# Linear-attention context (k^T v) computed as four 32-column quadrant matmuls per token tile, with a double-buffered kv and an in-place relu

A Trainium2 kernel in raw Bass, reviewed for correctness before it was run.

## The reference

~~~python
import numpy as np
import jax
import jax.numpy as jnp
def _softmax(x, axis=-1):
    return jax.nn.softmax(x, axis=axis)
def _gelu(x):
    return jax.nn.gelu(x, approximate=True)
def _silu(x):
    return jax.nn.silu(x)
def _sigmoid(x):
    return jax.nn.sigmoid(x)
def _layernorm(x, axis=-1, eps=1e-05):
    m = jnp.mean(x, axis=axis, keepdims=True)
    v = jnp.var(x, axis=axis, keepdims=True)
    return (x - m) / jnp.sqrt(v + eps)
def _scatter_add(tgt, idx, src, axis=0):
    return tgt.at[idx].add(src)
def _segment_sum(src, seg, n):
    return jax.ops.segment_sum(src, seg, n)
kernel_name = 'mk_conv_preact_d2_conv_nchw256_r2_c597e8'
def setup_inputs(seed: int=0):
    np.random.seed(seed)
    _w = jnp.asarray
    def _rec_inputs():
        import jax
        import jax.numpy as jnp
        _gk = jax.random.key(seed)
        x = -8.268e-05 + 0.9999 * jax.random.normal(jax.random.fold_in(_gk, 1), (4, 128, 112, 112), jnp.float32)
        return x
    x = _rec_inputs()
    def _L0_conv_setup():
        import jax, jax.numpy as jnp
        import numpy as np
        WIN = 8
        HEADS = 8
        LN_EPS = 1e-05
        key = jax.random.key(seed)
        ks = jax.random.split(key, 4)
        B, C, H, W = (4, 128, 112, 112)
        x = jax.random.normal(ks[0], (B, C, H, W), jnp.float32)
        ln_gamma = jnp.ones((C,), jnp.float32)
        ln_beta = jnp.zeros((C,), jnp.float32)
        s_in = float(np.sqrt(6.0 / (C + 3 * C)))
        w_qkv = jax.random.uniform(ks[1], (3 * C, C), jnp.float32, -s_in, s_in)
        b_qkv = jnp.zeros((3 * C,), jnp.float32)
        s_out = float(np.sqrt(6.0 / (C + C)))
        w_out = jax.random.uniform(ks[2], (C, C), jnp.float32, -s_out, s_out)
        b_out = jnp.zeros((C,), jnp.float32)
        return {'x': x, 'ln_gamma': ln_gamma, 'ln_beta': ln_beta, 'w_qkv': w_qkv, 'b_qkv': b_qkv, 'w_out': w_out, 'b_out': b_out}
    _L0_conv_all = _L0_conv_setup()
    _L0_conv_in = {k: v for k, v in _L0_conv_all.items() if k in ('ln_gamma', 'ln_beta', 'w_qkv', 'b_qkv', 'w_out', 'b_out')}
    del _L0_conv_all
    def _L1_conv_setup():
        import jax, jax.numpy as jnp
        import numpy as np
        B, C, H, W = (8, 128, 32, 32)
        NH = 8
        CM = 1024
        EPS = 1e-05
        def _repbn(x, g, b, m, v, alpha):
            bn = (x - m) * jax.lax.rsqrt(v + EPS) * g + b
            return bn + alpha * x
        key = jax.random.key(seed)
        ks = jax.random.split(key, 16)
        n = lambda k, s: jax.random.normal(k, s, dtype=jnp.float32) * 0.02
        return {'x': jax.random.normal(ks[0], (B, C, H, W), dtype=jnp.float32), 'Wqkv': n(ks[1], (C, 3 * C)), 'bqkv': n(ks[2], (3 * C,)), 'dw_w': n(ks[3], (C, 1, 3, 3)), 'dw_b': n(ks[4], (C,)), 'Wproj': n(ks[5], (C, C)), 'bproj': n(ks[6], (C,)), 'bn1_g': jnp.ones((C,), jnp.float32), 'bn1_b': jnp.zeros((C,), jnp.float32), 'bn1_m': n(ks[7], (C,)), 'bn1_v': jax.random.uniform(ks[8], (C,), dtype=jnp.float32) + 0.5, 'alpha1': jnp.ones((1,), jnp.float32), 'Wfc1': n(ks[9], (C, CM)), 'bfc1': n(ks[10], (CM,)), 'Wfc2': n(ks[11], (CM, C)), 'bfc2': n(ks[12], (C,)), 'bn2_g': jnp.ones((C,), jnp.float32), 'bn2_b': jnp.zeros((C,), jnp.float32), 'bn2_m': n(ks[13], (C,)), 'bn2_v': jax.random.uniform(ks[14], (C,), dtype=jnp.float32) + 0.5, 'alpha2': jnp.ones((1,), jnp.float32)}
    _L1_conv_all = _L1_conv_setup()
    _L1_conv_in = {k: v for k, v in _L1_conv_all.items() if k in ('Wqkv', 'bqkv', 'dw_w', 'dw_b', 'Wproj', 'bproj', 'bn1_g', 'bn1_b', 'bn1_m', 'bn1_v', 'alpha1', 'Wfc1', 'bfc1', 'Wfc2', 'bfc2', 'bn2_g', 'bn2_b', 'bn2_m', 'bn2_v', 'alpha2')}
    del _L1_conv_all
    return {'x': x, 'L0_conv_ln_gamma': _L0_conv_in['ln_gamma'], 'L0_conv_ln_beta': _L0_conv_in['ln_beta'], 'L0_conv_w_qkv': _L0_conv_in['w_qkv'], 'L0_conv_b_qkv': _L0_conv_in['b_qkv'], 'L0_conv_w_out': _L0_conv_in['w_out'], 'L0_conv_b_out': _L0_conv_in['b_out'], 'L1_conv_Wqkv': _L1_conv_in['Wqkv'], 'L1_conv_bqkv': _L1_conv_in['bqkv'], 'L1_conv_dw_w': _L1_conv_in['dw_w'], 'L1_conv_dw_b': _L1_conv_in['dw_b'], 'L1_conv_Wproj': _L1_conv_in['Wproj'], 'L1_conv_bproj': _L1_conv_in['bproj'], 'L1_conv_bn1_g': _L1_conv_in['bn1_g'], 'L1_conv_bn1_b': _L1_conv_in['bn1_b'], 'L1_conv_bn1_m': _L1_conv_in['bn1_m'], 'L1_conv_bn1_v': _L1_conv_in['bn1_v'], 'L1_conv_alpha1': _L1_conv_in['alpha1'], 'L1_conv_Wfc1': _L1_conv_in['Wfc1'], 'L1_conv_bfc1': _L1_conv_in['bfc1'], 'L1_conv_Wfc2': _L1_conv_in['Wfc2'], 'L1_conv_bfc2': _L1_conv_in['bfc2'], 'L1_conv_bn2_g': _L1_conv_in['bn2_g'], 'L1_conv_bn2_b': _L1_conv_in['bn2_b'], 'L1_conv_bn2_m': _L1_conv_in['bn2_m'], 'L1_conv_bn2_v': _L1_conv_in['bn2_v'], 'L1_conv_alpha2': _L1_conv_in['alpha2']}
def reference(x, L0_conv_ln_gamma, L0_conv_ln_beta, L0_conv_w_qkv, L0_conv_b_qkv, L0_conv_w_out, L0_conv_b_out, L1_conv_Wqkv, L1_conv_bqkv, L1_conv_dw_w, L1_conv_dw_b, L1_conv_Wproj, L1_conv_bproj, L1_conv_bn1_g, L1_conv_bn1_b, L1_conv_bn1_m, L1_conv_bn1_v, L1_conv_alpha1, L1_conv_Wfc1, L1_conv_bfc1, L1_conv_Wfc2, L1_conv_bfc2, L1_conv_bn2_g, L1_conv_bn2_b, L1_conv_bn2_m, L1_conv_bn2_v, L1_conv_alpha2):
    import jax
    import jax.numpy as jnp
    def _L0_conv_ref(x, ln_gamma, ln_beta, w_qkv, b_qkv, w_out, b_out):
        import jax, jax.numpy as jnp
        import numpy as np
        WIN = 8
        HEADS = 8
        LN_EPS = 1e-05
        B, C, H, W = x.shape
        w = WIN
        h = HEADS
        d = C // h
        T = w * w
        xb = jnp.transpose(x, (0, 2, 3, 1))
        win = xb.reshape(B, H // w, w, W // w, w, C)
        win = win.transpose(0, 1, 3, 2, 4, 5).reshape(-1, T, C)
        mu = jnp.mean(win, axis=-1, keepdims=True)
        var = jnp.var(win, axis=-1, keepdims=True)
        xn = (win - mu) * jax.lax.rsqrt(var + LN_EPS) * ln_gamma + ln_beta
        qkv = xn @ w_qkv.T + b_qkv
        q, k, v = jnp.split(qkv, 3, axis=-1)
        def to_heads(t):
            return t.reshape(t.shape[0], T, h, d).transpose(0, 2, 1, 3)
        q, k, v = (to_heads(q), to_heads(k), to_heads(v))
        scale = 1.0 / np.sqrt(d)
        scores = jnp.einsum('nhqd,nhkd->nhqk', q * scale, k)
        attn = jax.nn.softmax(scores, axis=-1)
        o = jnp.einsum('nhqk,nhkd->nhqd', attn, v)
        o = o.transpose(0, 2, 1, 3).reshape(-1, T, C)
        o = o @ w_out.T + b_out
        out = o.reshape(B, H // w, W // w, w, w, C)
        out = out.transpose(0, 1, 3, 2, 4, 5).reshape(B, H, W, C)
        return jnp.transpose(out, (0, 3, 1, 2))
    def _L1_conv_ref(x, Wqkv, bqkv, dw_w, dw_b, Wproj, bproj, bn1_g, bn1_b, bn1_m, bn1_v, alpha1, Wfc1, bfc1, Wfc2, bfc2, bn2_g, bn2_b, bn2_m, bn2_v, alpha2):
        import jax, jax.numpy as jnp
        import numpy as np
        B, C, H, W = (8, 128, 32, 32)
        NH = 8
        CM = 1024
        EPS = 1e-05
        def _repbn(x, g, b, m, v, alpha):
            bn = (x - m) * jax.lax.rsqrt(v + EPS) * g + b
            return bn + alpha * x
        b, c, h, w = x.shape
        n = h * w
        hd = c // NH
        scale = hd ** (-0.5)
        t = x.reshape(b, c, n).transpose(0, 2, 1)
        qkv = (t @ Wqkv + bqkv).reshape(b, n, 3, NH, hd).transpose(2, 0, 3, 1, 4)
        q, k, v = (qkv[0], qkv[1], qkv[2])
        q = jax.nn.relu(q) * scale
        k = jax.nn.relu(k)
        ctx = jnp.einsum('bhnd,bhne->bhde', k, v)
        out = jnp.einsum('bhnd,bhde->bhne', q, ctx)
        out = out.transpose(0, 2, 1, 3).reshape(b, n, c)
        img = out.transpose(0, 2, 1).reshape(b, c, h, w)
        img = jax.lax.conv_general_dilated(img, dw_w, (1, 1), 'SAME', feature_group_count=c)
        img = img + dw_b[None, :, None, None]
        out = img.reshape(b, c, n).transpose(0, 2, 1)
        out = out @ Wproj + bproj
        t = _repbn(t + out, bn1_g, bn1_b, bn1_m, bn1_v, alpha1)
        ff = jax.nn.gelu(t @ Wfc1 + bfc1, approximate=False) @ Wfc2 + bfc2
        t = _repbn(t + ff, bn2_g, bn2_b, bn2_m, bn2_v, alpha2)
        return t.transpose(0, 2, 1).reshape(b, c, h, w)
    def _gn(v, G=32, eps=1e-05):
        B_, C_, H_, W_ = v.shape
        g = v.reshape(B_, G, C_ // G, H_, W_)
        m = jnp.mean(g, axis=(2, 3, 4), keepdims=True)
        s = jnp.var(g, axis=(2, 3, 4), keepdims=True)
        return ((g - m) / jnp.sqrt(s + eps)).reshape(v.shape)
    def _ln_c(v, eps=1e-06):
        m = jnp.mean(v, axis=1, keepdims=True)
        s = jnp.var(v, axis=1, keepdims=True)
        return (v - m) / jnp.sqrt(s + eps)
    def _ln_t(v, eps=1e-05):
        m = jnp.mean(v, axis=-1, keepdims=True)
        s = jnp.var(v, axis=-1, keepdims=True)
        return (v - m) / jnp.sqrt(s + eps)
    def _to_tokens(v):
        B_, C_, H_, W_ = v.shape
        return v.reshape(B_, C_, H_ * W_).transpose(0, 2, 1)
    def _from_tokens(t, like):
        B_, C_, H_, W_ = like.shape
        return t.transpose(0, 2, 1).reshape(B_, C_, H_, W_)
    x = x + _L0_conv_ref(_gn(x), L0_conv_ln_gamma, L0_conv_ln_beta, L0_conv_w_qkv, L0_conv_b_qkv, L0_conv_w_out, L0_conv_b_out)
    x = x + _L1_conv_ref(_gn(x), L1_conv_Wqkv, L1_conv_bqkv, L1_conv_dw_w, L1_conv_dw_b, L1_conv_Wproj, L1_conv_bproj, L1_conv_bn1_g, L1_conv_bn1_b, L1_conv_bn1_m, L1_conv_bn1_v, L1_conv_alpha1, L1_conv_Wfc1, L1_conv_bfc1, L1_conv_Wfc2, L1_conv_bfc2, L1_conv_bn2_g, L1_conv_bn2_b, L1_conv_bn2_m, L1_conv_bn2_v, L1_conv_alpha2)
    return x
_drawn_inputs = setup_inputs
def setup_inputs(seed=0):
    import zlib
    import numpy as np
    out = dict(_drawn_inputs(seed))
    spreads = {'L0_conv_ln_gamma': (1.0, 0.6),
     'L0_conv_ln_beta': (0.0, 0.1),
     'L0_conv_b_qkv': (0.0, 0.1),
     'L0_conv_b_out': (0.0, 0.1),
     'L1_conv_bn1_g': (1.0, 0.2),
     'L1_conv_bn1_b': (0.0, 0.1),
     'L1_conv_bn2_g': (1.0, 0.2),
     'L1_conv_bn2_b': (0.0, 0.398)}
    factors = {'L1_conv_dw_b': 8.0,
     'L1_conv_bproj': 3.263,
     'L1_conv_bn1_m': 6.448,
     'L1_conv_bfc1': 8.0,
     'L1_conv_bfc2': 7.736,
     'L1_conv_bn2_m': 8.0}
    for name, (base, spread) in spreads.items():
        noise = np.random.default_rng([zlib.crc32(name.encode()), seed]).standard_normal(out[name].shape)
        drawn = base * np.exp(spread * noise) if base else spread * noise
        out[name] = jnp.asarray(drawn.astype(out[name].dtype))
    for name, factor in factors.items():
        out[name] = (out[name] * factor).astype(out[name].dtype)
    return out
~~~

## The kernel before

This version passed the check below.

Parts that the change does not touch are left out, as marked.

~~~python
from contextlib import ExitStack
import numpy as np
import concourse.bass as bass
from concourse import mybir
F32 = mybir.dt.float32
BF16 = mybir.dt.bfloat16
F32R = mybir.dt.float32r
ALU = mybir.AluOpType
ACT = mybir.ActivationFunctionType
AX = mybir.AxisListType
P = 128
NIMG, C, H, W = 4, 128, 112, 112
HW = H * W
WIN, NH, HD = 8, 8, 16
STRIP_ROWS = WIN
STRIPS = H // STRIP_ROWS
STRIP = STRIP_ROWS * W
GROUP_PAIRS = (4, 3)
GROUP_FIRST = (0, 4)
GROUPS = 2 * STRIPS
NG = NIMG * GROUPS
QUADS = 4
VCOLS = 2 * (HD + 1)
BLOCK_ROWS = 4
BLOCK = BLOCK_ROWS * W
BLOCKS = H // BLOCK_ROWS
NB = NIMG * BLOCKS
CM = 1024
NF = CM // P
QUADS_D = BLOCKS // 4
GN_STRIP = 12
GN_LEAD = 3
SPLIT_J = (0, 2, 3, 5)
NS = len(SPLIT_J)
WHOLE_J = tuple(j for j in range(NF) if j not in SPLIT_J)
FC1_BANKS = 4
FC2_LAG = 4
CTX_LAG = 2
QW = W + 2
RING = 4 * BLOCK_ROWS + 2
KV_CHUNKS = ((0, 2), (2, 2), (4, 2), (6, 1))
TAPS = [(dy, dx) for dy in range(3) for dx in range(3)]
NTAP = len(TAPS)
GN_EPS, LN_EPS, BN_EPS = 1e-5, 1e-5, 1e-5
VEC = ["gamma", "beta", "bq", "bk", "bout", "dwb", "bproj", "g1", "b1", "m1", "v1", "a1", "bfc2",
       "g2", "b2", "m2", "v2", "a2", "mask_lo", "mask_hi", "bv", "blq"]
NVEC = len(VEC)
WMATS = ["wq", "wk", "wv", "wout", "lwq", "lwk", "lwv", "wproj"]
CMATS = ["ident", "gmat", "cmask", "bias_lk", "bias_lv"]
def build(nc, x_d, vec_d, fc1b_d, dw_d, wm_d, cm_d, w1_d, w2_d, sel_d, out_d):
    with ExitStack() as ctx:
        def sb(name, shape, dt=F32, stack=ctx):
            return stack.enter_context(nc.sbuf_tensor(name, shape, dt))
        def sem(name):
            return ctx.enter_context(nc.semaphore(name))
        x1_d = nc.dram_tensor("x1", (NIMG, C, HW), F32, kind="Internal").ap()
        ximg = sb("ximg", [P, HW])
        vec = sb("vec", [P, NVEC])
        fc1b = sb("fc1b", [P, NF])
        dw = sb("dw", [P, 9])
        wm = sb("wm", [P, len(WMATS), P])
        cm = sb("cm", [P, len(CMATS), P])
        w1s = [sb(f"w1_{n}", [P, CM], F32R) for n in ("hi", "lo")]
        w2 = sb("w2", [P, NF, P])
# ... lines 65 to 74 left out
        gmv = sb("gmv", [P, 2, 2])
        gdev = sb("gdev", [P, 2])
        gvar = sb("gvar", [P, 2])
        gc = sb("gc", [P, 2, NIMG, 2])
        ctxm = sb("ctxm", [P, P])
        gpar = sb("gpar", [P, NIMG, 2])
        def v(name, n=1):
            k = VEC.index(name)
            return vec[:, k:k + n]
        def wmat(name):
            return wm[:, WMATS.index(name), :]
        def cmat(name):
            return cm[:, CMATS.index(name), :]
        PAR = ["bq_s", "bk_lo", "bk_hi", "s1", "B1", "cb", "s2", "B2", "r1", "r2", "K1", "K2"]
        def par_(name):
            k = PAR.index(name)
            return par[:, k:k + 1]
        stack_s = ExitStack()
        w1f = sb("w1f", [P, CM], F32, stack_s)
        sel_f = sb("sel_f", [P, 4 * P], F32, stack_s)
        stack_s.close()
        tfull = sb("tfull", [P, 2, STRIP])
        tsth = sb("tsth", [P, 2, STRIP], F32R)
        tstl = sb("tstl", [P, 2, STRIP], F32R)
        kv = sb("kv", [P, 4, 2, 2, P])
        krel = sb("krel", [P, 4, 2, P])
        stack_b = ExitStack()
        xs = sb("xs", [P, STRIP], F32, stack_b)
        sel16 = sb("sel16", [P, 4, P], BF16, stack_b)
        vx = sb("vx", [P, 2, 8, QUADS, VCOLS], F32, stack_b)
        qs = sb("qs", [P, 2, 8, 64], F32, stack_b)
        mx = sb("mx", [P, 2, P], BF16, stack_b)
        xg = sb("xg", [P, 2, 512], F32, stack_b)
        lnst = sb("lnst", [P, 2, 4, 6], F32, stack_b)
        lnmv = sb("lnmv", [P, 2, 4, 2], F32, stack_b)
        lnve = sb("lnve", [P, 2, 4], F32, stack_b)
        lnrs = sb("lnrs", [P, 2, 4], F32, stack_b)
        xc = sb("xc", [P, 2, 512], F32, stack_b)
        xn = sb("xn", [P, 2, 512], F32, stack_b)
        xns = [sb(f"xn_{n}", [P, 2, 512], F32R, stack_b) for n in ("hi", "lo")]
        kx = sb("kx", [P, 2, 8, 2, 64], F32, stack_b)
        q16 = sb("q16", [P, 2, 8, 64], BF16, stack_b)
        k16 = sb("k16", [P, 2, 8, 2, 64], BF16, stack_b)
        mt16 = sb("mt16", [P, 2, P], BF16, stack_b)
        prob = sb("prob", [P, QUADS, 8, 64], F32, stack_b)
        rden = sb("rden", [P, 2, 4, 8], F32, stack_b)
        oh = sb("oh", [P, 2, 512], F32, stack_b)
        ot = sb("ot", [P, 2, 512], F32, stack_b)
        ob = sb("ob", [P, 2, 512], F32, stack_b)
        stack_b.close()
# ... lines 125 to 144 left out
        bank = [ctx.enter_context(nc.psum_tensor(f"bank{n}", [P, 512], F32)) for n in range(8)]
# ... lines 146 to 242 left out
        NCONST = 5 + QUADS
# ... lines 244 to 250 left out
        def group_loop(eng, step, prologue, epilogue):
            prologue()
            def strip(i, s):
                for gg in range(2):
                    def near(k, g=(i * STRIPS + s) * 2 + gg if isinstance(s, int) else None):
                        return g is None or 0 <= g + k < NG
                    step((i * STRIPS + s) * 2 + gg, i, s, gg, near)
# ... lines 258 to 272 left out
        def block_loop(eng, step):
            def four(i, h):
                for u in range(4):
                    def near(k, b=i * BLOCKS + h * 4 + u if isinstance(h, int) else None):
                        return b is None or 0 <= b + k < NB
                    def at(k):
# ... lines 279 to 303 left out
        def _(sp):
            for dst, src in ((vec, vec_d), (fc1b, fc1b_d), (dw, dw_d), (wm, wm_d), (cm, cm_d)):
                sp.dma_start(dst[:], src).then_inc(consts_loaded, 16)
            for j in range(QUADS):
                sp.dma_start(sel_f[32 * j:32 * j + 32, :], sel_d[:, 0:4 * P]).then_inc(consts_loaded, 16)
# ... lines 309 to 317 left out
            def swap_strip(i, s):
                S = i * STRIPS + s
# ... lines 320 to 329 left out
                sp.dma_start(ximg[:, bass.ds(s * STRIP, STRIP)],
                             src[:, bass.ds(s * STRIP, STRIP)]).then_inc(xb_loaded, 16)
            load_xs(0, 0)
            for i in range(NIMG):
# ... lines 334 to 352 left out
            def load_next(i, h, sp_, base):
# ... lines 354 to 358 left out
                sp.dma_start(ximg[:, bass.ds(s * STRIP, STRIP)],
                             src[:, bass.ds(s * STRIP, STRIP)]).then_inc(xl_loaded[sp_], 16)
            def freed_c(i, h):
                for sp_ in range(2):
# ... lines 363 to 480 left out
        def _(act):
# ... lines 482 to 487 left out
            def late_high():
                act.wait_ge(late_loaded, 32)
                a.activation(w1s[0][:], w1f[:], ACT.Copy)
                for k, j in enumerate(SPLIT_J):
                    m = a.activation(w2s[0][:, k, :], w2[:, j, :], ACT.Copy)
                m.then_inc(late_hi, 1)
            def xn_evac(G, gg):
                n = P * GROUP_PAIRS[gg]
                act.wait_ge(xnt_mm, G + 1)
                a.activation(xn[:, gg, 0:n], bank[5][:, 0:n], ACT.Identity, bias=v("beta"),
                             scale=v("gamma"))
                a.activation(xns[0][:, gg, 0:n], bank[5][:, 0:n], ACT.Identity, bias=v("beta"),
                             scale=v("gamma")).then_inc(xn_ready, 1)
            def q_evac(G, gg):
                n = P * GROUP_PAIRS[gg]
                act.wait_ge(q_mm, G + 1)
                a.activation(qs[:, gg, 0:n // 64].rearrange("p w q -> p (w q)"), bank[6][:, 0:n], ACT.Identity,
                             bias=par_("bq_s"), scale=float(HD) ** -0.5).then_inc(q_ready, 1)
            def k_evac(G, gg):
                n = P * GROUP_PAIRS[gg]
                act.wait_ge(k_mm, G + 1)
                kp = bank[4][:, 0:n].rearrange("p (w k) -> p w k", k=64)
                a.activation(kx[:, gg, 0:n // 64, 0, :], kp, ACT.Identity, bias=par_("bk_lo"),
                             scale=v("mask_lo"))
                a.activation(kx[:, gg, 0:n // 64, 1, :], kp, ACT.Identity, bias=par_("bk_hi"),
                             scale=v("mask_hi")).then_inc(k_ready, 1)
            def v_evac(G, gg):
                act.wait_ge(v_mm, G + 1)
                for dst, src in value_blocks(gg):
                    m = a.activation(dst, src, ACT.Copy)
                m.then_inc(v_ready, 1)
            def exps(G, gg):
                n = P * GROUP_PAIRS[gg]
                act.wait_ge(st_mm, G + 1)
                for j in range(QUADS):
                    m = a.activation(prob[:, j, 0:n // 64].rearrange("p w q -> p (w q)"), bank[j][:, 0:n], ACT.Exp)
                m.then_inc(prob_ready, 1)
            def ot_evac(G, gg):
                n = P * GROUP_PAIRS[gg]
                act.wait_ge(ot_mm, G + 1)
                a.activation(ot[:, gg, 0:n], bank[6][:, 0:n], ACT.Identity, bias=v("bv")).then_inc(ot_ready, 1)
            def ob_evac(G, gg, reuse):
                n = P * GROUP_PAIRS[gg]
                act.wait_ge(out_mm, G + 1)
                if reuse:
                    act.wait_ge(x1_ready, G - 1)
                a.activation(ob[:, gg, 0:n], bank[4][:, 0:n], ACT.Identity, bias=v("bout"))\
                    .then_inc(ob_ready, 1)
            def prologue():
# ... lines 537 to 540 left out
                xn_evac(1, 1)
            def step(G, i, s, gg, near):
                ng = 1 - gg
                if near(1):
                    q_evac(G + 1, ng)
                    k_evac(G + 1, ng)
                if near(-1):
                    ot_evac(G - 1, ng)
                exps(G, gg)
                if gg == 1 and near(1):
                    v_evac(G + 1, ng)
                if near(-1):
                    ob_evac(G - 1, ng, near(-3))
                if near(2):
                    xn_evac(G + 2, gg)
                if i == 0 and at_norms(i, s) and gg == 0:
                    late_high()
            def epilogue():
                ot_evac(NG - 1, 1)
                ob_evac(NG - 1, 1, True)
            group_loop(act, step, prologue, epilogue)
            def high_strip(S, sp):
                act.wait_ge(tfull_ready, S + 1)
                a.activation(tsth[:, sp, :], tfull[:, sp, :], ACT.Copy).then_inc(tsth_ready, 1)
            def strip_c(S):
                for cc, (_, n) in enumerate(KV_CHUNKS):
                    K = S * len(KV_CHUNKS) + cc
                    act.wait_ge(kv_ready, K + 1)
                    a.activation(krel[:, cc, 0:n, :], kv[:, cc, 0:n, 0, :], ACT.Relu)\
                        .then_inc(krel_ready, 1)
            high_strip(0, 0)
            with act.Fori(0, NIMG * STRIPS // 2 - 1) as h:
                high_strip(h * 2 + 1, 1)
                strip_c(h * 2)
                high_strip(h * 2 + 2, 0)
                strip_c(h * 2 + 1)
            high_strip(NIMG * STRIPS - 1, 1)
            strip_c(NIMG * STRIPS - 2)
            strip_c(NIMG * STRIPS - 1)
            def tb_high(B, bb):
                act.wait_ge(tf_ready, B + 1)
                a.activation(tbh[:, bb, :], tf[:, bb, :], ACT.Copy).then_inc(tbh_ready, 1)
            def q_high(B, bb, prev=True, n=4):
                act.wait_ge(lq_mm, B + 1)
                if prev:
                    act.wait_ge(ql_ready, B)
                a.activation(qf[:], bank[n][:, 0:BLOCK], ACT.Relu, bias=v("blq"))
                a.activation(qh[:, bb, :], bank[n][:, 0:BLOCK], ACT.Relu, bias=v("blq"))\
                    .then_inc(qh_ready, 1)
            def o_read(B, u, prev=True, after=True, n=4):
                act.wait_ge(o_mm, B + 1)
                rows = bank[n][:, 0:BLOCK].rearrange("p (r c) -> p r c", c=W)
                for ring, row in ring_copies(u, prev, after):
                    a.activation(oring[:, ring, 1:W + 1], rows[:, row, :], ACT.Copy)
                a.activation(oring[:, ring_rows(u), 1:W + 1], rows, ACT.Copy).then_inc(o_ready, 1)
            def dw_high(B):
                act.wait_ge(tap_ready, (B + 1) * NTAP)
                a.activation(dwh[:], bank[5][:, 0:BLOCK], ACT.Copy).then_inc(dwh_ready, 1)
            def scaled_x(i, b, bb):
                a.activation(ub[:, bb, :], ximg[:, bass.ds(b * BLOCK, BLOCK)], ACT.Identity,
                             bias=gpar[:, i, 1:2], scale=gpar[:, i, 0:1]).then_inc(u_ready, 1)
            def t1_high(B, bb):
                act.wait_ge(t1_ready, B + 1)
                a.activation(t1h[:, bb, :], t1[:, bb, :], ACT.Copy).then_inc(t1h_ready, 1)
                a.activation(wb[:, bb, :], t1[:, bb, :], ACT.Identity, bias=par_("K2"),
                             scale=par_("s2")).then_inc(wb_ready, 1)
            def hidden(B, j):
                H = B * NF + j
                act.wait_ge(h_mm, H + 1)
                if j not in SPLIT_J:
                    a.activation(hw[:, WHOLE_J.index(j), :], bank[j % FC1_BANKS][:, 0:BLOCK], ACT.Gelu,
                                 bias=fc1b[:, j:j + 1]).then_inc(hf_ready, 1)
                    return
                k = SPLIT_J.index(j)
                if k >= 2:
                    act.wait_ge(hl_ready, B * NS + k - 1)
                a.activation(hf[:, k % 2, :], bank[j % FC1_BANKS][:, 0:BLOCK], ACT.Gelu,
                             bias=fc1b[:, j:j + 1]).then_inc(hf_ready, 1)
                act.wait_ge(hf_ready, H + 1)
                a.activation(hh[:, k, :], hf[:, k % 2, :], ACT.Copy).then_inc(hh_ready, 1)
            def step_d(Q, B, u, near, at):
# ... lines 622 to 632 left out
                if near(4):
                    b = at(4)[1]
                    o_read(B + 4, u, prev=not (isinstance(b, int) and b == 0),
                           after=not (isinstance(b, int) and b == BLOCKS - 1))
            act.wait_ge(gpar_ready, 1)
            act.wait_ge(oring_clear, 1)
            tb_high(0, 0)
            tb_high(1, 1)
            q_high(0, 0, prev=False, n=0)
            tb_high(2, 0)
            q_high(1, 1, n=1)
            for k in range(2, 4):
                o_read(k - 2, k - 2, prev=False, n=4 + k)
                tb_high(k + 1, (k + 1) % 2)
                q_high(k, k % 2, n=k)
# ... lines 648 to 654 left out
        def _(dve):
            d = nc.vector
            dve.wait_ge(consts_loaded, 16 * NCONST)
            d.tensor_copy(ident16[:], cmat("ident"))
            dve.wait_ge(ones_set, 3)
            d.tensor_copy(sel16[:].rearrange("p a b -> p (a b)"), sel_f[:]).then_inc(consts_cast, 1)
            d.tensor_scalar(par_("bq_s"), v("bq"), float(HD) ** -0.5, None, ALU.mult)
            d.tensor_tensor(par_("bk_lo"), v("bk"), v("mask_lo"), ALU.mult)
            d.tensor_tensor(par_("bk_hi"), v("bk"), v("mask_hi"), ALU.mult)
            d.tensor_scalar(par_("s1"), v("v1"), BN_EPS, None, ALU.add).then_inc(par_sq, 1)
            d.tensor_scalar(par_("s2"), v("v2"), BN_EPS, None, ALU.add).then_inc(par_sq, 1)
# ... lines 666 to 670 left out
            d.tensor_tensor(par_("r1"), par_("r1"), v("g1"), ALU.mult)
            d.tensor_tensor(par_("r2"), par_("r2"), v("g2"), ALU.mult).then_inc(par_chain, 1)
            dve.wait_ge(par_chain, 3)
            d.tensor_tensor(par_("B1"), v("m1"), par_("r1"), ALU.mult)
# ... lines 675 to 707 left out
            def norm_spread(n, kinds):
# ... lines 709 to 714 left out
                dve.wait_ge(gdev1, n * 2 + 2)
                d.tensor_tensor(gdev[:, k0:k1], gdev[:, k0:k1], gdev[:, k0:k1], ALU.mult).then_inc(gdev_ready, 1)
            def norm_variance(n, kinds):
                k0, k1 = kinds[0][0], kinds[-1][0] + 1
# ... lines 719 to 721 left out
            def gn_apply(G, image, s, gg):
# ... lines 723 to 725 left out
                d.tensor_scalar(by_window(xg[:, gg, :], gg), windows(s, gg), gc[:, 0, image, 0:1],
                                gc[:, 0, image, 1:2], ALU.mult, ALU.add).then_inc(xg_ready, 1)
            def ln_stats(G, gg):
                n = GROUP_PAIRS[gg]
# ... lines 730 to 766 left out
            def normalise(G, gg, h):
                k = min(2, GROUP_PAIRS[gg] - 2 * h)
                dve.wait_ge(pv_mm, G * 2 + 1 + h)
                src = bank[6 + h][:, 0:k * QUADS * VCOLS].rearrange("p (t e c) -> p t e c", e=8, c=HD + 1)
                d.reciprocal(rden[:, gg, 2 * h:2 * h + k, :], src[:, :, :, HD]).then_inc(rden_ready, 1)
                dve.wait_ge(rden_ready, G * 2 + 1 + h)
                r = rden[:, gg, 2 * h:2 * h + k, :].unsqueeze(3).to_broadcast([P, k, 8, HD])
                dst = oh[:, gg, 2 * P * h:2 * P * h + P * k].rearrange("p (t e c) -> p t e c", e=8, c=HD)
                d.tensor_tensor(dst, src[:, :, :, 0:HD], r, ALU.mult).then_inc(oh_ready[h], 1)
            def bn_halves(dst, src):
                for h in range(2):
                    m = d.bn_stats(dst(h), src[:, h * BLOCK:(h + 1) * BLOCK])
# ... lines 779 to 800 left out
            def step(G, i, s, gg, near):
# ... lines 802 to 811 left out
                if norms:
                    norm_variance(i + 1, norms_at(i))
                if i + 1 < NIMG and isinstance(s, int) and s == 0:
                    next_stats(i, gg)
                if near(2):
# ... lines 817 to 829 left out
                if gg == 0:
                    v_evac(G + 1, ng)
                    if i + 1 < NIMG and not (isinstance(s, int) and (s == 0 or s >= GN_STRIP)):
                        next_stats(i, s + 2)
                else:
                    if near(-2):
                        strip_stats(*strip_back(i, s), G - 1)
                    if i + 1 < NIMG and isinstance(s, int) and s == 0:
                        next_stats(i, 2)
                    if i == 0 and isinstance(s, int) and s == STRIPS - 1:
                        late_low()
            def epilogue():
                normalise(NG - 1, 1, 0)
                normalise(NG - 1, 1, 1)
            for s in range(STRIPS):
                dve.wait_ge(x0_loaded[s % 2], 16 * (s // 2 + 1))
                m = bn_halves(lambda h: gst1[:, s * 2 + h, :], ximg[:, s * STRIP:(s + 1) * STRIP])
            m.then_inc(gst_ready, 1)
            dve.wait_ge(par_ready, 1)
            hold(dve)
            norm_moments(((0, 0),))
            norm_spread(0, ((0, 0),))
            norm_variance(0, ((0, 0),))
            dve.wait_ge(gcoef_ready, 1)
            group_loop(dve, step, prologue, epilogue)
            def norm_strip(i, h, sp):
                s = h * 2 + sp
                if i == 0:
                    dve.wait_ge(xb_loaded, ((NIMG - 1) * STRIPS + s + 1) * 16)
                else:
                    dve.wait_ge(xl_loaded[sp], ((i - 1) * (STRIPS // 2) + h + 1) * 16)
                hold(dve)
                if not (i == 0 and isinstance(h, int) and h == 0):
                    dve.wait_ge(tstl_ready, i * STRIPS + s - 1)
                d.tensor_scalar(tfull[:, sp, :], ximg[:, bass.ds(s * STRIP, STRIP)], gc[:, 1, i, 0:1],
                                gc[:, 1, i, 1:2], ALU.mult, ALU.add).then_inc(tfull_ready, 1)
            def strip_c(S):
                for cc, (_, n) in enumerate(KV_CHUNKS):
                    dve.wait_ge(kv_mm, S * len(KV_CHUNKS) + cc + 1)
                    src = bank[2 + cc][:, 0:2 * P * n].rearrange("p (t c) -> p t c", c=2 * P)
                    bias = cm[:, CMATS.index("bias_lk"):CMATS.index("bias_lk") + 2, :]\
                        .rearrange("p (a b) c -> p a (b c)", a=1).to_broadcast([P, n, 2 * P])
                    d.tensor_tensor(kv[:, cc, 0:n].rearrange("p t b c -> p t (b c)"), src, bias,
                                    ALU.add).then_inc(kv_ready, 1)
            def context_masked(i):
                dve.wait_ge(ctx_mm, (i + 1) * (STRIPS * len(KV_CHUNKS)))
                if i > 0:
                    dve.wait_ge(ctxm_ready, i * 3)
                d.tensor_tensor(ctxm[:], bank[6 + i % 2][:, 0:P], cmat("cmask"), ALU.mult).then_inc(ctxm_ready, 1)
                dve.wait_ge(ctxm_ready, i * 3 + 1)
                d.tensor_copy(ctxs[0][:, i, :], ctxm[:]).then_inc(ctxm_ready, 1)
                dve.wait_ge(ctxm_ready, i * 3 + 2)
                d.tensor_tensor(ctxs[1][:, i, :], ctxm[:], ctxs[0][:, i, :].bitcast(F32), ALU.subtract)\
                    .then_inc(ctxm_ready, 1)
            dve.wait_ge(gcoef_ready, NIMG + 1)
            norm_strip(0, 0, 0)
            norm_strip(0, 0, 1)
            for i in range(NIMG):
                def pair(h):
                    for sp in range(2):
                        strip_c(i * STRIPS + h * 2 + sp)
                        if i == 0 and isinstance(h, int) and h == 0 and sp == 0:
                            strip_stats(NIMG - 1, STRIPS - 1, NG)
                        if not (isinstance(h, int) and h == STRIPS // 2 - 1):
                            norm_strip(i, h + 1, sp)
                        elif i + 1 < NIMG:
                            if i + 1 == NIMG - 1 and sp == 0:
                                dve.wait_ge(gcoef_ready, NIMG + 2)
                            norm_strip(i + 1, 0, sp)
                pair(0)
                with dve.Fori(1, STRIPS // 2 - 1) as h:
                    pair(h)
                pair(STRIPS // 2 - 1)
                if i == 0:
                    norm_moments(((1, NIMG - 1),))
                    norm_spread(NIMG + 1, ((1, NIMG - 1),))
                    norm_variance(NIMG + 1, ((1, NIMG - 1),))
                else:
                    context_masked(i - 1)
            def norm_block(Q, u, image, b, bb):
                if u % 2 == 0:
                    dve.wait_ge(xl_loaded[u % 4 // 2], ((NIMG - 1) * QUADS_D + Q + u // 4 + 1) * 16)
                    hold(dve)
                d.tensor_scalar(tf[:, bb, :], ximg[:, bass.ds(b * BLOCK, BLOCK)], gc[:, 1, image, 0:1],
                                gc[:, 1, image, 1:2], ALU.mult, ALU.add).then_inc(tf_ready, 1)
            def tb_low(B, bb):
                dve.wait_ge(tbh_ready, B + 1)
                d.tensor_tensor(tbl[:, bb, :], tf[:, bb, :], tbh[:, bb, :].bitcast(F32), ALU.subtract)\
                    .then_inc(tbl_ready, 1)
            def q_low(B, bb):
                dve.wait_ge(qh_ready, B + 1)
                d.tensor_tensor(ql[:, bb, :], qf[:], qh[:, bb, :].bitcast(F32), ALU.subtract)\
                    .then_inc(ql_ready, 1)
            def taps(B, u, k0, k1, image, last=False, first=False):
                acc = bank[5][:, 0:BLOCK].rearrange("p (r c) -> p r c", c=W)
                for k in range(k0, k1):
                    dy, dx = TAPS[k]
                    if k == 0:
                        if not first:
                            dve.wait_ge(dwl_ready, B)
                        dve.wait_ge(o_ready, B + 1 if last else B + 2)
                        if last:
                            dve.wait_ge(pad_ready, image + 1)
                    else:
                        dve.wait_ge(tap_ready, B * NTAP + k)
                    src = oring[:, BLOCK_ROWS * u + dy:BLOCK_ROWS * (u + 1) + dy, dx:dx + W]
                    if k == 0:
                        m = d.tensor_scalar(acc, src, dw[:, k:k + 1], None, ALU.mult)
                    else:
                        m = d.scalar_tensor_tensor(acc, src, dw[:, k:k + 1], acc, ALU.mult, ALU.add)
                    m.then_inc(tap_ready, 1)
            def dw_low(B):
# ... lines 942 to 944 left out
            def mix(B, bb):
                dve.wait_ge(u_ready, B + 1)
                dve.wait_ge(proj_mm, B + 1)
                d.scalar_tensor_tensor(t1[:, bb, :], bank[4][:, 0:BLOCK], par_("s1"), ub[:, bb, :],
                                       ALU.mult, ALU.add).then_inc(t1_ready, 1)
            def t1_low(B, bb):
                dve.wait_ge(t1h_ready, B + 1)
                d.tensor_tensor(t1l[:, bb, :], t1[:, bb, :], t1h[:, bb, :].bitcast(F32),
                                ALU.subtract).then_inc(t1l_ready, 1)
            def finish(B, S, bb, reuse):
# ... lines 955 to 958 left out
                d.scalar_tensor_tensor(yb[:, bb, :], bank[6 + bb][:, 0:BLOCK], par_("s2"), xw[:, bb, :],
                                       ALU.mult, ALU.add).then_inc(y_ready, 1)
            def step_d(Q, B, u, near, at):
                if near(-1):
# ... lines 963 to 967 left out
                def taps_ahead(k0, k1):
                    if near(2):
                        image, b = at(2)
                        taps(B + 2, (u + 2) % 4, k0, k1, image, isinstance(b, int) and b == BLOCKS - 1)
                taps_ahead(0, 3)
                if near(4):
# ... lines 974 to 1009 left out
        def _(pe):
# ... lines 1011 to 1013 left out
            pe.wait_ge(consts_cast, 1)
            mm(bank[7][:, 0:1], wmat("wproj"), v("dwb"), start=True, stop=True).then_inc(cb_mm, 1)
            pe.wait_ge(weights_lo, 1)
            def group_means(n, kinds):
                k0, k1 = kinds[0][0], kinds[-1][0] + 1
                pe.wait_ge(gmv_ready, n + 1)
                mm(bank[7][:, 440 + 2 * k0:440 + 2 * k1], cmat("gmat"), mv[:, k0:k1, :].rearrange("p k c -> p (k c)"),
                   start=True, stop=True).then_inc(gmean_mm, 1)
            def group_variances(n, kinds):
                k0, k1 = kinds[0][0], kinds[-1][0] + 1
# ... lines 1024 to 1031 left out
            def ln_back(G, gg):
# ... lines 1033 to 1035 left out
                m.then_inc(xnt_mm, 1)
            def split_mm(out, w, x, start=True, stop=True):
                mm(out, w[0], x[0], start=start, stop=False)
                mm(out, w[1], x[0], start=False, stop=False)
# ... lines 1040 to 1081 left out
            def attend(G, gg, h):
                for t in range(2 * h, min(2 * h + 2, GROUP_PAIRS[gg])):
                    for j in range(QUADS):
                        for w2 in range(2):
                            c = (t % 2) * QUADS * VCOLS + j * VCOLS
                            m = mm(bank[6 + h][64 * w2:64 * w2 + 64, c:c + VCOLS],
                                   prob[:, j, 2 * t + w2, :], vx[:, gg, 2 * t + w2, j, :], start=True, stop=True)
                m.then_inc(pv_mm, 1)
            def out_transpose(G, gg):
                pe.wait_ge(oh_ready[0], G + 1)
                pe.wait_ge(oh_ready[1], G + 1)
                for t in range(GROUP_PAIRS[gg]):
                    m = tr(bank[6][:, P * t:P * t + P], oh[:, gg, P * t:P * t + P], cmat("ident"))
                m.then_inc(ot_mm, 1)
            def out_project(G, gg):
                n = P * GROUP_PAIRS[gg]
                pe.wait_ge(ot_ready, G + 1)
                mm(bank[4][:, 0:n], wmat("wout"), ot[:, gg, 0:n], start=True, stop=True).then_inc(out_mm, 1)
            def prologue():
                ln_transpose(0, 0)
# ... lines 1102 to 1147 left out
                    ln_back(G + 2, gg)
            def epilogue():
                G = NG - 1
                pe.wait_ge(prob_ready, G + 1)
                pe.wait_ge(v_ready, G + 1)
                attend(G, 1, 0)
                attend(G, 1, 1)
                out_transpose(G, 1)
                pe.wait_ge(ob_ready, G)
                out_project(G, 1)
            group_means(0, ((0, 0),))
            group_variances(0, ((0, 0),))
            group_loop(pe, step, prologue, epilogue)
            NK = len(KV_CHUNKS)
            def lkv(S, sp, cc):
                t0, n = KV_CHUNKS[cc]
                for t in range(n):
                    c = slice(P * (t0 + t), P * (t0 + t) + P)
                    for k, (x, w) in enumerate(((tsth, lws[0]), (tsth, lws[1]), (tstl, lws[0]))):
                        if cc == 0 and t == 0 and k == 2:
                            pe.wait_ge(tstl_ready, S + 1)
                        m = mm(bank[2 + cc][:, 2 * P * t:2 * P * t + 2 * P], x[:, sp, c],
                               w[:, 1:3, :].rearrange("p a b -> p (a b)"), start=(k == 0), stop=(k == 2))
                m.then_inc(kv_mm, 1)
            def context(i, K, cc, first=False, last=False):
                n = KV_CHUNKS[cc][1]
                pe.wait_ge(krel_ready, K + 1)
                for t in range(n):
                    m = mm(bank[6 + i % 2][:, 0:P], krel[:, cc, t, :], kv[:, cc, t, 1, :],
                           start=(first and t == 0), stop=(last and t == n - 1), skip_group_check=True)
                m.then_inc(ctx_mm, 1)
            def strip_c(i, s, sp):
                S = i * STRIPS + s
                start = isinstance(s, int) and s == 0
                pe.wait_ge(tsth_ready, S + 1)
                for cc in range(NK):
                    lkv(S, sp, cc)
                    lagged, c = S * NK + cc - CTX_LAG, (cc - CTX_LAG) % NK
                    if not start:
                        context(i, lagged, c)
                    elif cc >= CTX_LAG:
                        if cc == CTX_LAG and i > 1:
                            pe.wait_ge(ctxm_ready, i * 3 - 3)
                        context(i, lagged, c, first=(cc == CTX_LAG))
                    elif i > 0:
                        context(i - 1, lagged, c, last=(cc == CTX_LAG - 1))
            pe.wait_ge(ob_ready, NG)
            for i in range(NIMG):
                strip_c(i, 0, 0)
                strip_c(i, 1, 1)
                with pe.Fori(1, STRIPS // 2) as h:
                    for sp in range(2):
                        strip_c(i, h * 2 + sp, sp)
                if i == 0:
                    group_means(NIMG + 1, ((1, NIMG - 1),))
                    group_variances(NIMG + 1, ((1, NIMG - 1),))
                    pe.wait_ge(gvar_ready, NIMG + 2)
            for cc in range(NK - CTX_LAG, NK):
                context(NIMG - 1, NIMG * STRIPS * NK - NK + cc, cc, last=(cc == NK - 1))
            def lq(B, bb, n=4):
                pe.wait_ge(tbh_ready, B + 1)
                pe.wait_ge(tbl_ready, B + 1)
                split_mm(bank[n][:, 0:BLOCK], [w[:, 0, :] for w in lws],
                         [tbh[:, bb, :], tbl[:, bb, :]]).then_inc(lq_mm, 1)
            def attention_out(B, image, bb, n=4):
                pe.wait_ge(ql_ready, B + 1)
                split_mm(bank[n][:, 0:BLOCK], [c[:, image, :] for c in ctxs], [qh[:, bb, :], ql[:, bb, :]])\
                    .then_inc(o_mm, 1)
            def project(B):
                pe.wait_ge(dwl_ready, B + 1)
                split_mm(bank[4][:, 0:BLOCK], [w[:, 3, :] for w in lws], [dwh[:], dwl[:]])\
                    .then_inc(proj_mm, 1)
            def fc1(B, bb, j):
                if j >= FC1_BANKS:
                    pe.wait_ge(hf_ready, B * NF + j - FC1_BANKS + 1)
                out = bank[j % FC1_BANKS][:, 0:BLOCK]
                if j == 0:
                    pe.wait_ge(t1l_ready, B + 1)
                split_mm(out, [x[:, P * j:P * j + P] for x in w1s], [t1h[:, bb, :], t1l[:, bb, :]])\
                    .then_inc(h_mm, 1)
            def fc2(B, bb, j):
                out = bank[6 + bb][:, 0:BLOCK]
                first, last = j == 0, j == NF - 1
                if j in SPLIT_J:
                    k = SPLIT_J.index(j)
                    pe.wait_ge(hl_ready, B * NS + k + 1)
                    m = split_mm(out, [w[:, k, :] for w in w2s], [hh[:, k, :], hl[:, k, :]],
                                 start=first, stop=last)
                else:
                    pe.wait_ge(hf_ready, B * NF + j + 1)
                    m = mm(out, w2[:, j, :], hw[:, WHOLE_J.index(j), :], start=first, stop=last)
                if last:
                    m.then_inc(ff_mm, 1)
            def step_d(Q, B, u, near, at):
# ... lines 1242 to 1260 left out
            lq(1, 1, n=1)
            pe.wait_ge(ctxm_ready, NIMG * 3)
            for k in range(4):
                if k >= 2:
# ... lines 1265 to 1270 left out
_HEAD_ORDER = np.concatenate([np.arange(HD) + HD * (j + 4 * s) for j in range(QUADS) for s in range(2)])
def _constants():
# ... lines 1273 to 1275 left out
    head = np.arange(P) // HD
    cmask = (head[:, None] == head[None, :]).astype(np.float32) * np.float32(HD ** -0.5)
    sel = np.zeros((32, 16, P), np.float32)
    for r in range(32):
        sel[r, r // 2, 64 * (r % 2):64 * (r % 2) + 64] = -1.0
    mask_lo = ((np.arange(P) // HD) % 2 == 0).astype(np.float32)
    return eye, gmat, cmask, sel, mask_lo, np.float32(1) - mask_lo
def kernel(**inputs):
    import concourse.bacc as _bacc
    from concourse.bass_utils import run_bass_kernel_spmd as _run
    a = {k: np.asarray(t) for k, t in inputs.items()}
    eye, gmat, cmask, sel, mask_lo, mask_hi = _constants()
    o = _HEAD_ORDER
    wqkv, bqkv = a["L0_conv_w_qkv"], a["L0_conv_b_qkv"]
# ... lines 1290 to 1323 left out
    args = [nc.dram_tensor(k, t.shape, mybir.dt.from_np(t.dtype), kind="ExternalInput").ap()
            for k, t in arrays.items()]
    args.append(nc.dram_tensor("y_out", (NIMG, C, HW), F32, kind="ExternalOutput").ap())
# ... lines 1327 to 1330 left out
~~~

## The change

The context of the second block is block-diagonal by head, so only the 32x32 diagonal blocks are needed. The change replaces each 128x128 context matmul by four matmuls, each writing one 32-partition PSUM quadrant at columns 0 to 31. The masking step broadcasts those 32 columns against the head mask to rebuild the full matrix. The separate `krel` buffer goes: `kv` gets two strip slots, the relu runs in place on the k half, and the context of a whole strip is issued during the next strip's k/v projection.

~~~diff
--- before.py
+++ after.py
@@ -35,8 +35,9 @@
 WHOLE_J = tuple(j for j in range(NF) if j not in SPLIT_J)
 FC1_BANKS = 4
 FC2_LAG = 4
 CTX_LAG = 2
+QUAD = P // QUADS
 QW = W + 2
 RING = 4 * BLOCK_ROWS + 2
 KV_CHUNKS = ((0, 2), (2, 2), (4, 2), (6, 1))
 TAPS = [(dy, dx) for dy in range(3) for dx in range(3)]
@@ -95,10 +96,9 @@
         stack_s.close()
         tfull = sb("tfull", [P, 2, STRIP])
         tsth = sb("tsth", [P, 2, STRIP], F32R)
         tstl = sb("tstl", [P, 2, STRIP], F32R)
-        kv = sb("kv", [P, 4, 2, 2, P])
-        krel = sb("krel", [P, 4, 2, P])
+        kv = sb("kv", [P, 2, 4, 2, 2, P])
         stack_b = ExitStack()
         xs = sb("xs", [P, STRIP], F32, stack_b)
         sel16 = sb("sel16", [P, 4, P], BF16, stack_b)
         vx = sb("vx", [P, 2, 8, QUADS, VCOLS], F32, stack_b)
@@ -561,23 +561,23 @@
             group_loop(act, step, prologue, epilogue)
             def high_strip(S, sp):
                 act.wait_ge(tfull_ready, S + 1)
                 a.activation(tsth[:, sp, :], tfull[:, sp, :], ACT.Copy).then_inc(tsth_ready, 1)
-            def strip_c(S):
+            def strip_c(S, sp):
                 for cc, (_, n) in enumerate(KV_CHUNKS):
                     K = S * len(KV_CHUNKS) + cc
                     act.wait_ge(kv_ready, K + 1)
-                    a.activation(krel[:, cc, 0:n, :], kv[:, cc, 0:n, 0, :], ACT.Relu)\
+                    a.activation(kv[:, sp, cc, 0:n, 0, :], kv[:, sp, cc, 0:n, 0, :], ACT.Relu)\
                         .then_inc(krel_ready, 1)
             high_strip(0, 0)
             with act.Fori(0, NIMG * STRIPS // 2 - 1) as h:
                 high_strip(h * 2 + 1, 1)
-                strip_c(h * 2)
+                strip_c(h * 2, 0)
                 high_strip(h * 2 + 2, 0)
-                strip_c(h * 2 + 1)
+                strip_c(h * 2 + 1, 1)
             high_strip(NIMG * STRIPS - 1, 1)
-            strip_c(NIMG * STRIPS - 2)
-            strip_c(NIMG * STRIPS - 1)
+            strip_c(NIMG * STRIPS - 2, 0)
+            strip_c(NIMG * STRIPS - 1, 1)
             def tb_high(B, bb):
                 act.wait_ge(tf_ready, B + 1)
                 a.activation(tbh[:, bb, :], tf[:, bb, :], ACT.Copy).then_inc(tbh_ready, 1)
             def q_high(B, bb, prev=True, n=4):
@@ -862,21 +862,23 @@
                 if not (i == 0 and isinstance(h, int) and h == 0):
                     dve.wait_ge(tstl_ready, i * STRIPS + s - 1)
                 d.tensor_scalar(tfull[:, sp, :], ximg[:, bass.ds(s * STRIP, STRIP)], gc[:, 1, i, 0:1],
                                 gc[:, 1, i, 1:2], ALU.mult, ALU.add).then_inc(tfull_ready, 1)
-            def strip_c(S):
+            def strip_c(S, sp):
                 for cc, (_, n) in enumerate(KV_CHUNKS):
                     dve.wait_ge(kv_mm, S * len(KV_CHUNKS) + cc + 1)
                     src = bank[2 + cc][:, 0:2 * P * n].rearrange("p (t c) -> p t c", c=2 * P)
                     bias = cm[:, CMATS.index("bias_lk"):CMATS.index("bias_lk") + 2, :]\
                         .rearrange("p (a b) c -> p a (b c)", a=1).to_broadcast([P, n, 2 * P])
-                    d.tensor_tensor(kv[:, cc, 0:n].rearrange("p t b c -> p t (b c)"), src, bias,
+                    d.tensor_tensor(kv[:, sp, cc, 0:n].rearrange("p t b c -> p t (b c)"), src, bias,
                                     ALU.add).then_inc(kv_ready, 1)
             def context_masked(i):
-                dve.wait_ge(ctx_mm, (i + 1) * (STRIPS * len(KV_CHUNKS)))
+                dve.wait_ge(ctx_mm, (i + 1) * STRIPS)
                 if i > 0:
                     dve.wait_ge(ctxm_ready, i * 3)
-                d.tensor_tensor(ctxm[:], bank[6 + i % 2][:, 0:P], cmat("cmask"), ALU.mult).then_inc(ctxm_ready, 1)
+                quads = bank[6 + i % 2][:, 0:QUAD].rearrange("p (j c) -> p j c", j=1).to_broadcast([P, QUADS, QUAD])
+                d.tensor_tensor(ctxm[:].rearrange("p (j c) -> p j c", j=QUADS), quads,
+                                cmat("cmask").rearrange("p (j c) -> p j c", j=QUADS), ALU.mult).then_inc(ctxm_ready, 1)
                 dve.wait_ge(ctxm_ready, i * 3 + 1)
                 d.tensor_copy(ctxs[0][:, i, :], ctxm[:]).then_inc(ctxm_ready, 1)
                 dve.wait_ge(ctxm_ready, i * 3 + 2)
                 d.tensor_tensor(ctxs[1][:, i, :], ctxm[:], ctxs[0][:, i, :].bitcast(F32), ALU.subtract)\
@@ -886,9 +888,9 @@
             norm_strip(0, 0, 1)
             for i in range(NIMG):
                 def pair(h):
                     for sp in range(2):
-                        strip_c(i * STRIPS + h * 2 + sp)
+                        strip_c(i * STRIPS + h * 2 + sp, sp)
                         if i == 0 and isinstance(h, int) and h == 0 and sp == 0:
                             strip_stats(NIMG - 1, STRIPS - 1, NG)
                         if not (isinstance(h, int) and h == STRIPS // 2 - 1):
                             norm_strip(i, h + 1, sp)
@@ -1168,30 +1170,33 @@
                             pe.wait_ge(tstl_ready, S + 1)
                         m = mm(bank[2 + cc][:, 2 * P * t:2 * P * t + 2 * P], x[:, sp, c],
                                w[:, 1:3, :].rearrange("p a b -> p (a b)"), start=(k == 0), stop=(k == 2))
                 m.then_inc(kv_mm, 1)
-            def context(i, K, cc, first=False, last=False):
-                n = KV_CHUNKS[cc][1]
-                pe.wait_ge(krel_ready, K + 1)
-                for t in range(n):
-                    m = mm(bank[6 + i % 2][:, 0:P], krel[:, cc, t, :], kv[:, cc, t, 1, :],
-                           start=(first and t == 0), stop=(last and t == n - 1), skip_group_check=True)
+            def contexts(i, S, sp, first=False, last=False):
+                pe.wait_ge(krel_ready, S * NK + NK)
+                for cc, (_, n) in enumerate(KV_CHUNKS):
+                    for t in range(n):
+                        for j in range(QUADS):
+                            c = slice(QUAD * j, QUAD * j + QUAD)
+                            m = mm(bank[6 + i % 2][c, 0:QUAD], kv[:, sp, cc, t, 0, c], kv[:, sp, cc, t, 1, c],
+                                   start=(first and cc == 0 and t == 0), stop=(last and cc == NK - 1 and t == n - 1),
+                                   skip_group_check=True)
                 m.then_inc(ctx_mm, 1)
             def strip_c(i, s, sp):
                 S = i * STRIPS + s
                 start = isinstance(s, int) and s == 0
                 pe.wait_ge(tsth_ready, S + 1)
                 for cc in range(NK):
+                    if not (start and i == 0):
+                        pe.wait_ge(kv_ready, S * NK + cc - NK + 1)
                     lkv(S, sp, cc)
-                    lagged, c = S * NK + cc - CTX_LAG, (cc - CTX_LAG) % NK
-                    if not start:
-                        context(i, lagged, c)
-                    elif cc >= CTX_LAG:
-                        if cc == CTX_LAG and i > 1:
-                            pe.wait_ge(ctxm_ready, i * 3 - 3)
-                        context(i, lagged, c, first=(cc == CTX_LAG))
-                    elif i > 0:
-                        context(i - 1, lagged, c, last=(cc == CTX_LAG - 1))
+                    if cc == CTX_LAG - 1:
+                        if not start:
+                            if isinstance(s, int) and s == 1 and i > 1:
+                                pe.wait_ge(ctxm_ready, i * 3 - 3)
+                            contexts(i, S - 1, 1 - sp, first=(isinstance(s, int) and s == 1))
+                        elif i > 0:
+                            contexts(i - 1, S - 1, 1 - sp, last=True)
             pe.wait_ge(ob_ready, NG)
             for i in range(NIMG):
                 strip_c(i, 0, 0)
                 strip_c(i, 1, 1)
@@ -1201,10 +1206,9 @@
                 if i == 0:
                     group_means(NIMG + 1, ((1, NIMG - 1),))
                     group_variances(NIMG + 1, ((1, NIMG - 1),))
                     pe.wait_ge(gvar_ready, NIMG + 2)
-            for cc in range(NK - CTX_LAG, NK):
-                context(NIMG - 1, NIMG * STRIPS * NK - NK + cc, cc, last=(cc == NK - 1))
+            contexts(NIMG - 1, NIMG * STRIPS - 1, 1, last=True)
             def lq(B, bb, n=4):
                 pe.wait_ge(tbh_ready, B + 1)
                 pe.wait_ge(tbl_ready, B + 1)
                 split_mm(bank[n][:, 0:BLOCK], [w[:, 0, :] for w in lws],
~~~

## The check

The check is the build for the chip, then a run in the instruction-level simulator with its race detector on. The run must end, and the outputs must be finite and agree with the reference within bounds. The ways it can end:

A. it passes
B. a data race: two accesses to the same memory (SBUF, PSUM or DRAM) that nothing orders, a PSUM bank conflict among them
C. a semaphore race: a wait that different increments can meet, or an increment or clear that is not ordered with a wait and can change what the wait sees
D. deadlock or hang: instructions wait on each other for ever, whether the build finds the cycle, the simulator stops, or the run times out
E. NaN or inf turns up in an output or on the way
F. wrong values: finite, but they differ from the reference by more than the check allows
G. a read of memory that was never written or still holds another tile's data, or an access out of bounds
H. the build refuses the kernel: no space, an operand or instruction that the hardware rules do not allow, or a check of the builder such as low-precision accumulation
I. the chip stops the program with an error

## The review, before the run

**kv slots.** DVE writes `kv[:, sp, cc, 0:n]` for strip S after `kv_mm >= S*4+cc+1`. The slot was last read by `contexts` of strip S-2. PE issues that in strip S-1 after `lkv(S-1, 1-sp, 1)`, hence before any `lkv(S, ...)`. PE completes in order, so `kv_mm` covers the reads. ACT's in-place relu of S-2 is ordered too, because `contexts` waited on `krel_ready` first. Safe.

**In-place relu.** Input and output are the same access pattern on ACT, after `kv_ready >= K+1`. PE reads both halves only after `krel_ready >= S*NK + NK`, all four chunks of that strip. DVE's write of the v half is ordered through the same chain.

**Banks 2 to 5.** The old lagged context wait kept `lkv` from overwriting a bank DVE was still reading. The new guard is `pe.wait_ge(kv_ready, S * NK + cc - NK + 1)`, which is (S-1)*4+cc+1: exactly the drain of the same bank one strip earlier. At S=0 no guard is needed, since `tsth_ready >= 1` follows `norm_strip(0, 0, 0)`, after DVE's whole group loop, and `ob_ready >= NG` closes ACT's reads.

**Slot parity.** Strip s uses sp = s % 2, and STRIPS = 14 is even. `contexts(i, S - 1, 1 - sp)` is right inside an image. At s=0 it reads slot 1 for strip 13 of image i-1. The closing `contexts(NIMG - 1, NIMG * STRIPS - 1, 1, last=True)` handles strip 55.

**ctx_mm.** One increment per strip: 13 within the image, plus one in the next image's strip 0 or after the loop. That is 14 per image and matches `(i + 1) * STRIPS`. `krel_ready` and `kv_ready` keep 224 increments.

**Accumulation flags.** The Trainium skill's PSUM page says a first matmul clears written bits over its bank and the 32-partition quadrants it writes. Each of the four j outputs is one whole quadrant with its own start at `cc == 0 and t == 0`, so no group clears another. All 128 partitions of columns 0 to 31 get written.

**Reuse of banks 6 and 7.** For i > 1 the first context, at s=1, waits `ctxm_ready >= 3i-3`, the total after `context_masked(i-2)`. Image 1's use of bank 7 still follows `gvar_ready >= NIMG + 2`. After the last image, PE waits for `NIMG * 3` before the stage that needs those banks. The final `krel_ready` wait covers all 224 drains before banks 2 and 3 are reused.

**Deadlock.** ACT runs `high_strip(S)` before `strip_c(S-1)`, so PE gets its strip-S operand, then finds strip S-1's relu. DVE reaches `context_masked(i-2)` at the end of image i-1, needing only PE's strip 0 of that image. No cycle found.

**Mask algebra.** `quads` repeats the 32 columns four times. `cmask` is nonzero only where row and column share a head, so only block j' = j survives in quadrant j. Two 16-wide heads fit exactly in a quadrant. Each kept element sums the same products as before.

**Shapes and operand rules.** The broadcast follows the existing `bias` pattern, with one PSUM input to the DVE op. fp32 matmuls with a shifted output partition already run in `attend` at partition 64; the skill's tensor engine page allows 0, 32, 64 and 96 as column positions.

**Space.** `kv` grows from 8 to 16 KiB per partition and `krel` returns 4 KiB: net +4 KiB. The visible base tensors, estimates for the hidden split weights and the inferred last-stage buffers come to about 206.5 KB. The skill's SBUF page leaves about 208 KiB (212,992 bytes). The stage-B and later overlays start at the same shifted base, so their mutual overlap should not change.

**Least trust.** The SBUF total, because several allocations are not shown; next, the output at partition 96, which no shown line used before.

A 0.83, B 0.04, C 0.01, D 0.03, E 0.01, F 0.03, G 0.01, H 0.04, I 0.00

Forecast: A

## The result

The version passed the check. It also gave the right result on a Trainium2 chip.

## An earlier try

An earlier version of this change failed with a data race:

~~~text
PsumBankConflict: PSUM bank conflict (core 0): DVE READ(bank2) and the earlier PE WRITE(bank2) both use PSUM bank 2, partitions 0-31, and nothing orders them: the earlier instruction is PE instruction #13474 and engine DVE is only synchronized with PE instructions through #13457. Two engines may not access one 2048-byte PSUM bank within the same 32-partition quadrant at the same time, reads included and whether or not their bytes overlap (here partitions 0-127 on PE and 0-127 on DVE): the bank is one single-ported RAM per partition and the hardware does not arbitrate. On trn2 the NEFF runs to completion and NRT reports TRAINIUM_NC_ERROR_TYPE_PSUM_COLLISION (NRT_EXEC_COMPLETED_WITH_ERR, code 1004), a colliding read can return corrupted data and a colliding Activation or DVE write is mostly dropped; measured for every pairing of a PE write, an Activation read or write and a DVE read or write in one block, clean across quadrants and across banks. Order the two with a semaphore wait, or put them on different banks. (neuron-cc's scheduler fences such pairs, in a pass concourse does not run; Tile serializes the accesses to each PSUM bank.)
[cut]
~~~

From that version to this one:

~~~diff
--- before.py
+++ after.py
@@ -1180,18 +1180,20 @@
                             m = mm(bank[6 + i % 2][c, 0:QUAD], kv[:, sp, cc, t, 0, c], kv[:, sp, cc, t, 1, c],
                                    start=(first and cc == 0 and t == 0), stop=(last and cc == NK - 1 and t == n - 1),
                                    skip_group_check=True)
                 m.then_inc(ctx_mm, 1)
             def strip_c(i, s, sp):
                 S = i * STRIPS + s
                 start = isinstance(s, int) and s == 0
                 pe.wait_ge(tsth_ready, S + 1)
                 for cc in range(NK):
+                    if not (start and i == 0):
+                        pe.wait_ge(kv_ready, S * NK + cc - NK + 1)
                     lkv(S, sp, cc)
                     if cc == CTX_LAG - 1:
                         if not start:
                             if isinstance(s, int) and s == 1 and i > 1:
                                 pe.wait_ge(ctxm_ready, i * 3 - 3)
                             contexts(i, S - 1, 1 - sp, first=(isinstance(s, int) and s == 1))
                         elif i > 0:
                             contexts(i - 1, S - 1, 1 - sp, last=True)
             pe.wait_ge(ob_ready, NG)
~~~

## Why

**Banks 2 to 5, the place the earlier try decides.** PE's `lkv(S, sp, cc)` overwrites bank 2+cc. DVE's `strip_c` reads that bank for strip S-1 after `kv_mm`. The line that makes PE wait for that read is `pe.wait_ge(kv_ready, S * NK + cc - NK + 1)`, which is (S-1)*4+cc+1, exactly the drain of the same chunk one strip earlier. At strip 1 it gives 1, 2, 3, 4; at strip 14 it gives 53 to 56.

The shown diff from the earlier try to this version is that wait and its `if`. Without it the run stopped with "DVE READ(bank2) and the earlier PE WRITE(bank2)". The other waits explain why:

- `tsth_ready >= S+1` needs `norm_strip` of strip S, which DVE runs after `strip_c(S-2)`. It says nothing of strip S-1.
- The wait inside `contexts` covers all of strip S-1, but it comes after `lkv(S, sp, 1)`. It protects banks 4 and 5, and comes too late for banks 2 and 3.

The message numbers fit the first pair of strips, if each `mm` is one instruction. DVE is synchronized through #13457, the end of chunk 0. Chunks 1, 2 and 3 take 6+6+3 matmuls, up to #13472, and #13474 is the second matmul of the next strip. Any strip after strip 0 would have 28 context matmuls in between.

In the version before the change, the protection was a side effect. The lagged `context` call before `lkv(S, cc)` waited for `krel_ready >= S*4+cc-2`, one chunk past what the bank needed. Batching the contexts once per strip removed it for banks 2 and 3.

**`kv` slots.** DVE refills slot sp for strip S after `kv_mm >= S*4+cc+1`. `contexts` of strip S-2 was issued before `lkv(S-1, 1-sp, 2)`, so in-order PE has finished its reads, and it had waited for ACT's relu. With one slot, DVE could refill `kv` while `contexts` still had to read it (not run).

**In-place relu.** `pe.wait_ge(krel_ready, S * NK + NK)` covers all four chunks. Waiting for only the first would let PE read keys ACT is still rewriting (not run).

**Counts.** `contexts` increments `ctx_mm` once per strip, 14 per image, and the wait is `(i + 1) * STRIPS`. Keeping the old factor of 4 would hang DVE (not run).

**Accumulation.** Each j writes its own 32-partition quadrant and has its own start at `cc == 0 and t == 0`. A start on j = 0 alone could leave the other three quadrants adding to what the bank already held, wherever their written bits are still set (not run). `cmask` then removes the broadcast copies outside each head.

**Not settled.** The full SBUF layout is not visible; the passing run shows that it fits, not by how much. No run isolates the waits for chunks 2 and 3, which the wait in `contexts` already covers.

## On a chip

The version gave the right result on a Trainium2 chip, so for that run nothing stays open on values, including outputs that start at partition 96. A bank conflict there depends on timing, and the tool message says that with one the program still runs to completion, with error code 1004 reported, so one good run would not by itself prove the ordering; the semaphore chain in the code does. This rests on the tool message, the code and the stated chip result.

## The review in hindsight

The forecast was right, and the deciding step was this: "The old lagged context wait kept `lkv` from overwriting a bank DVE was still reading. The new guard is `pe.wait_ge(kv_ready, S * NK + cc - NK + 1)`". It found what the removed wait had been protecting and checked that the new number names the same bank one strip earlier. The earlier try fails on that very ordering when the guard is absent.

The review gave the least trust to the SBUF total and then to the output at partition 96, which the shown code could not fully settle; both held. It did not say that banks 2 and 3 have no other guard. Working out what `tsth_ready` and the wait in `contexts` cover without it would have shown that from the code: `norm_strip` for strip S follows `strip_c(S-2)`, and `contexts` comes after `lkv(S, sp, 1)`. The SBUF figure was an estimate over hidden allocations and was marked as such.

## What to carry to other kernels

When a change moves or batches a consumer, list every buffer that its old waits protected, not only the operand they were written for. Here a wait on relu output also kept PE from overwriting PSUM banks that DVE had not yet drained. For each producer write, find the waits before it in program order and compute which earlier drain they prove. A wait that comes later in the same trip protects only the writes after it.
